# A change to a kernel

A Trainium2 kernel in Tile for eight cores. Each change is traced through the code before it is run; then its result is given, and at the end why.

## The kernel

This version passes the check below. Lines that stand in the diff are not repeated here, as marked.

~~~python
import concourse.bass as bass
from concourse import mybir
from concourse.masks import make_identity
ACT = mybir.ActivationFunctionType
ALU = mybir.AluOpType
AX = mybir.AxisListType
BF = mybir.dt.bfloat16
F32 = mybir.dt.float32
U32 = mybir.dt.uint32
HF = mybir.dt.float16
P = 125
T = 5
R = 8
NT = P * T
D = 128
FS = 512
# ... lines 17 to 23 stand in the diff
        "x": (X, None),
        "L0_gnn_h0": (X, None),
        "L0_ffn_W1s": (None, X),
        "L0_ffn_b1s": (X,),
        "L0_ffn_W1p": (X, None, None),
        "L0_ffn_b1p": (X, None),
        "L1_ffn_W1": (X, None, None),
        "L1_ffn_b1": (X, None),
    }
def kernel(tc, ins, outs):
    nc = tc.nc
    out = outs[0]
    adj = ins["adj"]
    y = ins["L0_gnn_y"]
    C = y.shape[1]
    PS = bass.MemoryType.PSUM
    with tc.tile_pool(name="c", bufs=1) as cp, \
         tc.tile_pool(name="w", bufs=2) as wp, \
         tc.tile_pool(name="ps", bufs=2, space=PS) as pp:
        def sb(shape, dt, name, tag=None):
            return cp.tile(shape, dt, name=name, tag=tag or name)
# ... lines 45 to 72 stand in the diff
        nc.vector.tensor_copy(ident16[:], ident[:])
        ident32 = sb([128, 128], F32, "ident32")
        nc.vector.tensor_copy(ident32[:], ident[:])
        rowsel = sb([128, 8], F32, "rowsel")
        nc.vector.tensor_reduce(rowsel[:], ident.rearrange("p (s c) -> p s c", c=16), AX.X, ALU.add)
        zero = sb([128, 512], BF, "zero")
        nc.gpsimd.memset(zero[:], 0.0)
        ones1 = sb([1, P], BF, "ones1")
        nc.vector.memset(ones1[:], 1.0)
        onec = sb([P, 1], BF, "onec")
        nc.vector.memset(onec[:], 1.0)
        cen = sb([128, 128], BF, "cen")
        nc.vector.tensor_scalar(cen[:], ident[:], -1.0 / D, None, ALU.add)
        onesr = sb([1, 128], BF, "onesr")
# ... lines 87 to 92 stand in the diff
        def ln_stats(src, k, nm):
            st = wp.tile([P, T, 6], F32, name="st" + nm, tag="st")
            mv = wp.tile([P, T, 2], F32, name="mv" + nm, tag="mv")
            for t in range(k):
                nc.vector.bn_stats(st[:, t, :], src[:, t, :])
                nc.vector.bn_aggr(mv[:, t, :], st[:, t, :])
            rs = wp.tile([P, T, 1], F32, name="rs" + nm, tag="rs")
            ve = wp.tile([P, T], F32, name="ve" + nm, tag="ve")
            nc.vector.tensor_scalar(ve[:, :k], mv[:, :k, 1], 1e-5, None, ALU.add)
            nc.gpsimd.tensor_tensor(rs[:, :k, 0], ve[:, :k], phalf[:, :k], ALU.pow)
            return mv, rs
# ... lines 104 to 141 stand in the diff
        for q in range(T):
            nc.tensor.transpose(yps[:, q, :P], ypo[:, q].rearrange("p a c -> p (a c)"), ident[:P, :P])
        yTo = sb([128, NT], BF, "yTo")
        nc.vector.tensor_copy(yTo.rearrange("c (t p) -> c t p", t=T), yps[:, :, :P])
# ... lines 146 to 226 stand in the diff
            n = k * P
            xT = wp.tile([128, 3 * P], HF, name="xT" + nm, tag="xT", bufs=2)
# ... lines 229 to 234 stand in the diff
            for t in range(k):
                nc.tensor.matmul(lps[:, t, :], xT[:, t * P:(t + 1) * P], wr32[:, layer * E:(layer + 1) * E],
                                 start=True, stop=(layer == 0))
                if layer == 1:
                    nc.tensor.matmul(lps[:, t, :], ones1[:], br[:], start=False, stop=True)
            lg = wp.tile([P, T, E], F32, name="lg" + nm, tag="lg")
            nc.vector.tensor_copy(lg[:, :k, :], lps[:, :k, :])
            mx = wp.tile([P, T, 8], F32, name="mx" + nm, tag="mx")
            ix = wp.tile([P, T, 8], U32, name="ix" + nm, tag="ix")
            for t in range(k):
                nc.vector.max(mx[:, t, :], lg[:, t, :])
                nc.vector.max_index(ix[:, t, :], mx[:, t, :], lg[:, t, :])
            ixf = wp.tile([P, T, 2], F32, name="ixf" + nm, tag="ixf")
            nc.vector.tensor_copy(ixf[:, :k, :], ix[:, :k, 0:2])
            g = wp.tile([P, T, E], F32, name="g" + nm, tag="g")
            o2 = wp.tile([P, T, E], F32, name="o2" + nm, tag="o2")
            io = iota8[:].unsqueeze(1).to_broadcast([P, k, E])
            nc.vector.tensor_tensor(g[:, :k, :], io, ixf[:, :k, 0:1].to_broadcast([P, k, E]), ALU.is_equal)
            nc.vector.tensor_tensor(o2[:, :k, :], io, ixf[:, :k, 1:2].to_broadcast([P, k, E]), ALU.is_equal)
            if layer == 0:
                w = wp.tile([P, T, 3], F32, name="w" + nm, tag="w")
                nc.vector.tensor_tensor(w[:, :k, 2], mx[:, :k, 0], mx[:, :k, 1], ALU.subtract)
                nc.scalar.activation(w[:, :k, 2], w[:, :k, 2], ACT.Tanh, scale=0.5)
                nc.vector.tensor_scalar(w[:, :k, 0], w[:, :k, 2], 0.5, 0.5, ALU.mult, ALU.add)
                nc.vector.tensor_scalar(w[:, :k, 1], w[:, :k, 2], -0.5, 0.5, ALU.mult, ALU.add)
                nc.vector.tensor_tensor(g[:, :k, :], g[:, :k, :], w[:, :k, 0:1].to_broadcast([P, k, E]), ALU.mult)
                nc.vector.tensor_tensor(o2[:, :k, :], o2[:, :k, :], w[:, :k, 1:2].to_broadcast([P, k, E]), ALU.mult)
                nc.vector.tensor_tensor(g[:, :k, :], g[:, :k, :], o2[:, :k, :], ALU.add)
            else:
                nc.vector.tensor_tensor(g[:, :k, :], g[:, :k, :], o2[:, :k, :], ALU.add)
                nc.vector.tensor_tensor(lg[:, :k, :], lg[:, :k, :], mx[:, :k, 0:1].to_broadcast([P, k, E]), ALU.subtract)
                nc.scalar.activation(lg[:, :k, :], lg[:, :k, :], ACT.Tanh, scale=0.5)
                nc.vector.tensor_scalar(o2[:, :k, :], lg[:, :k, :], -1.0, 1.0, ALU.mult, ALU.add)
                nc.vector.reciprocal(o2[:, :k, :], o2[:, :k, :])
                nc.vector.scalar_tensor_tensor(lg[:, :k, :], lg[:, :k, :], 1.0, o2[:, :k, :], ALU.add, ALU.mult)
                w = wp.tile([P, T, 3], F32, name="w" + nm, tag="w")
                nc.vector.tensor_reduce(w[:, :k, 0], lg[:, :k, :], AX.X, ALU.add)
                nc.vector.reciprocal(w[:, :k, 1], w[:, :k, 0])
                nc.vector.tensor_tensor(g[:, :k, :], g[:, :k, :], lg[:, :k, :], ALU.mult)
                nc.vector.tensor_tensor(g[:, :k, :], g[:, :k, :], w[:, :k, 1:2].to_broadcast([P, k, E]), ALU.mult)
            nb = E + 1 if layer == 0 else E
            gbf = wp.tile([P, T, E + 1], BF, name="gbf" + nm, tag="gbf")
            if layer == 0:
                nc.gpsimd.memset(gbf[:, :, E:E + 1], 1.0)
            nc.vector.tensor_copy(gbf[:, :k, :E], g[:, :k, :])
            gps = psA([E + 1, T, P + 3], BF, "gps" + nm)
            for t in range(k):
                nc.tensor.transpose(gps[:nb, t, :P], gbf[:, t, :nb], ident[:P, :P])
# ... lines 283 to 403 stand in the diff
~~~

## The check

Each version is built for the chip and then run in the instruction-level simulator with its race detector on. The run must end, and the outputs must be finite and agree with the reference within bounds. A version can fail by a data race, a semaphore race, a deadlock, NaN or inf, wrong values, a read of memory that it has not written, or a refusal by the build. The simulator fills memory that was never written with NaN and refuses most reads of bytes that still belong to an earlier tile. Tile gives a tile its slot at its first write; tiles of one tag take their slots in the order in which the code first writes them, while other ready work may be reordered; a deadlock over slots is found when the kernel is built. The race detector takes semaphore waits and drains, with what follows from them, as order. Queue order serves between TensorE's matmuls and transposes, except in the row-tile case below; on another engine it does not order a compute instruction's write after an earlier compute instruction's read, whatever the distance. It also counts as data races, when nothing orders them, two engines on one PSUM bank and 32-partition quadrant, reads included; two matmuls from different row tiles of one tiling mode into one bank and quadrant; and two Pool instructions in which different Q7 cores both read or both write the same 16 partitions, the cores being counted from each operand's start partition. A wait on an engine's compute instruction covers its earlier compute instructions. Most reads of SBUF or PSUM bytes last written under another tensor's name are refused, padding included.

## Change 1, to the kernel above

~~~diff
--- before.py
+++ after.py
@@ -17,7 +17,7 @@
 H1 = 256
 E = 8
 WC = FS + FS // R + H1
-GROUPS = ((0, 2), (2, 5))
+GROUPS = ((0, 3), (3, 5))
 def input_shard_spec():
     X = ("core_a", "core_b", "hbm")
     return {
@@ -45,28 +45,45 @@
         def psA(shape, dt, name):
             return pp.tile(shape, dt, name=name, tag="A")
         def psM(shape, dt, name):
-            return pp.tile(shape, dt, name=name, tag="M")
+            return pp.tile(shape, dt, name=name, tag="M", bufs=3)
+        NOSYNC = mybir.DependencyInfo(mybir.DependencyClass.NoSync, mybir.DependencyReason.DATA)
+        SYNC = mybir.DependencyInfo(mybir.DependencyClass.Sync, mybir.DependencyReason.DATA)
+        def after(inst, first, info=NOSYNC):
+            tc.add_manual_dep(inst.ins, first.ins.name, info, reason="issue order")
+        xj = sb([P, T, D], BF, "xj")
+        nc.sync.dma_start(out=xj[:], in_=ins["x"].rearrange("(t p) d -> p t d", t=T))
+        yl = sb([P, R * T, C], BF, "yl")
+        yv = y.rearrange("(k p) c -> p k c", p=P)
+        nc.sync.dma_start(out=yl[:, :16], in_=yv[:, :16])
         pid = nc.sync.partition_id()
         row0 = nc.sync.snap(pid * NT)
-        xo = sb([P, T, D], BF, "xo")
-        nc.sync.dma_start(out=xo[:], in_=ins["x"].rearrange("(t p) d -> p t d", t=T))
-        wq = sb([128, WC], BF, "wq")
-        nc.scalar.dma_start(out=wq[:, :FS], in_=ins["L0_ffn_W1p"][0])
-        nc.scalar.dma_start(out=wq[:, FS:FS + 64], in_=ins["L0_ffn_W1s"][:, :])
-        nc.scalar.dma_start(out=wq[:, FS + 64:], in_=ins["L1_ffn_W1"][0])
-        bq = sb([1, WC], BF, "bq")
-        nc.scalar.dma_start(out=bq[:, :FS], in_=ins["L0_ffn_b1p"][:, :])
-        nc.scalar.dma_start(out=bq[:, FS:FS + 64], in_=ins["L0_ffn_b1s"].rearrange("(o f) -> o f", o=1))
-        nc.scalar.dma_start(out=bq[:, FS + 64:], in_=ins["L1_ffn_b1"][:, :])
-        wr = sb([128, 2 * E], BF, "wr")
-        nc.scalar.dma_start(out=wr[:, :E], in_=ins["L0_ffn_Wr"][:, :])
-        nc.scalar.dma_start(out=wr[:, E:], in_=ins["L1_ffn_gate_w"][:, :])
-        br = sb([1, E], BF, "br")
-        nc.scalar.dma_start(out=br[:], in_=ins["L1_ffn_gate_b"].rearrange("(o f) -> o f", o=1))
-        yl = sb([P, R, T, C], BF, "yl")
-        nc.sync.dma_start(out=yl[:], in_=y.rearrange("(r t p) c -> p r t c", r=R, t=T))
         ylo = sb([P, T, C], BF, "ylo")
-        nc.sync.dma_start(out=ylo[:], in_=y[bass.ds(row0, NT), :].rearrange("(t p) c -> p t c", t=T))
+        for ta, tb in GROUPS:
+            nc.sync.dma_start(out=ylo[:, ta:tb], in_=y[bass.ds(row0 + ta * P, (tb - ta) * P), :]
+                              .rearrange("(p t) c -> p t c", t=tb - ta))
+        def load_rows(gi, r):
+            ta, tb = GROUPS[gi]
+            rc = wp.tile([P, 3, NT], BF, name="rc", tag="rc", bufs=8)
+            d = nc.sync.dma_start(out=rc[:, :tb - ta], in_=adj[bass.ds(row0 + ta * P, (tb - ta) * P), r * NT:(r + 1) * NT]
+                                  .rearrange("(p t) j -> p t j", t=tb - ta))
+            return rc, d
+        lead = [max(0, 256 - (tb - ta) * P) for ta, tb in GROUPS]
+        def load_cols(gi, r):
+            ta, tb = GROUPS[gi]
+            n = (tb - ta) * P + lead[gi]
+            bc = wp.tile([P, 3, NT], BF, name="bc", tag="rc", bufs=8)
+            bc = bc.rearrange("p a b -> p (a b)")[:, :T * n].rearrange("p (t i) -> p t i", t=T)
+            lo = ta * P - lead[gi]
+            d = nc.sync.dma_start(out=bc, in_=adj[r * NT:(r + 1) * NT, bass.ds(row0 + lo, n)]
+                                  .rearrange("(t p) i -> p t i", t=T))
+            return bc, d
+        queue = [("r", g, r) for g in range(len(GROUPS)) for r in range(R)] + [("c", g, r) for g in range(len(GROUPS)) for r in range(R)]
+        big = {}
+        def pump(upto):
+            while queue and len(big) < upto:
+                q = queue.pop(0)
+                big[q] = load_rows(*q[1:]) if q[0] == "r" else load_cols(*q[1:])
+        pump(2)
         ident = sb([128, 128], BF, "ident")
         make_identity(nc, ident[:])
         ident16 = sb([128, 128], HF, "ident16")
@@ -87,6 +104,8 @@
         nc.vector.memset(onesr[:], 1.0 / D)
         phalf = sb([P, T], F32, "phalf")
         nc.gpsimd.memset(phalf[:], -0.5)
+        gel = sb([1, P], BF, "gel")
+        nc.scalar.activation(gel[:], ones1[:], ACT.Gelu)
         iota8 = sb([P, E], F32, "iota8")
         nc.gpsimd.iota(iota8[:], pattern=[[1, E]], base=0, channel_multiplier=0,
                        allow_small_or_imprecise_dtypes=True)
@@ -104,38 +123,19 @@
         XA = D + 1
         xa0 = sb([P, T, XA], HF, "xa0")
         nc.gpsimd.memset(xa0[:, :, D:XA], 1.0)
-        mv, rs = ln_stats(xo, T, "0")
+        mv, rs = ln_stats(xj, T, "0")
         for t in range(T):
-            nc.vector.tensor_scalar(xa0[:, t, :D], xo[:, t, :], mv[:, t, 0:1], rs[:, t, 0:1],
+            xa_last = nc.vector.tensor_scalar(xa0[:, t, :D], xj[:, t, :], mv[:, t, 0:1], rs[:, t, 0:1],
                                     ALU.subtract, ALU.mult)
-        wps = psM([128, 1024], F32, "wps")
-        for a, b in ((0, 512), (512, WC)):
-            nc.tensor.matmul(wps[:, a:b], cen[:], wq[:, a:b], start=True, stop=False)
-            nc.tensor.matmul(wps[:, a:b], onesr[:], bq[:, a:b], start=False, stop=True)
-        wown = sb([128, WC], HF, "wown")
-        for a, b, c in ((0, FS, 4), (FS, FS + 64, 4), (FS + 64, WC, 2)):
-            nc.scalar.activation(wown[:, a:b].rearrange("d (c f) -> d c f", c=c),
-                                 wps[:, a:b].rearrange("d (f c) -> d c f", c=c), ACT.Copy)
-        wr32 = sb([128, 2 * E], F32, "wr32")
-        nc.vector.tensor_copy(wr32[:], wr[:])
-        wall = sb([128, R, WC], HF, "wall")
+        warm = psM([128, 512], F32, "warm")
+        for i in range(14):
+            nc.tensor.matmul(warm[:, :512], zero[:, :128], zero[:], start=True, stop=True)
         xall = sb([P, R, T * XA], HF, "xall", tag="xall")
-        with tc.collective(replica_groups=[list(range(R))], shared_outs=[wall[:], xall[:]], sems=2) as cc:
-            sx, sw = cc.sems
+        with tc.collective(replica_groups=[list(range(R))], shared_outs=[xall[:]], sems=1) as cc:
+            (sx,) = cc.sems
             nx = cc.remote_dma_broadcast_einops(xall[:], xa0.rearrange("p t d -> p (t d)"), remote_sem=sx,
                                                 repeat="R p f -> S p R f")
-            nw = cc.remote_dma_broadcast_einops(wall[:], wown[:], remote_sem=sw, repeat="R p f -> S p R f")
             cc.wait_inc(sx, nx, acquire=[xall[:]])
-            cc.wait_inc(sw, nw, acquire=[wall[:]])
-        wsh = sb([128, 4, R, FS // R // 4], HF, "wsh")
-        nc.gpsimd.tensor_copy(wsh[:], wall[:, :, FS:FS + 64].rearrange("d r (c f) -> d c r f", c=4))
-        wshf = wsh.rearrange("d c r f -> d (c r f)")
-        yT = sb([128, T, P], BF, "yT")
-        yps = psA([128, T, P + 3], BF, "yps")
-        for q in range(T):
-            nc.tensor.transpose(yps[:, q, :P], yl.rearrange("p r t c -> p (r t c)")[:, q * 128:(q + 1) * 128],
-                                ident[:P, :P])
-        nc.vector.tensor_copy(yT[:], yps[:, :, :P])
         ypo = sb([P, T, 8, C], BF, "ypo")
         nc.vector.tensor_copy(ypo[:], ylo[:].unsqueeze(2).to_broadcast([P, T, 8, C]))
         yps = psA([128, T, P + 3], BF, "yps")
@@ -146,81 +146,142 @@
         yr = sb([128, 8, NT], BF, "yr")
         for s8 in range(8):
             nc.vector.tensor_scalar(yr[:, s8, :], yTo[:], rowsel[:, s8:s8 + 1], None, ALU.mult)
+        yT = sb([128, T, P], BF, "yT")
+        def make_yT(a, b):
+            yps = psA([128, T, P + 3], BF, "yps")
+            for q in range(a, b):
+                nc.tensor.transpose(yps[:, q, :P], yl.rearrange("p k c -> p (k c)")[:, q * 128:(q + 1) * 128],
+                                    ident[:P, :P])
+            nc.scalar.activation(yT[:, a:b], yps[:, a:b, :P], ACT.Copy)
+        make_yT(0, 2)
+        def load_w1():
+            nc.sync.dma_start(out=wq[:, :FS], in_=ins["L0_ffn_W1p"][0])
+            nc.sync.dma_start(out=wq[:, FS:FS + 64], in_=ins["L0_ffn_W1s"][:, :])
+            nc.sync.dma_start(out=wq[:, FS + 64:], in_=ins["L1_ffn_W1"][0])
+            nc.sync.dma_start(out=bq[:, :FS], in_=ins["L0_ffn_b1p"][:, :])
+            nc.sync.dma_start(out=bq[:, FS:FS + 64], in_=ins["L0_ffn_b1s"].rearrange("(o f) -> o f", o=1))
+            nc.sync.dma_start(out=bq[:, FS + 64:], in_=ins["L1_ffn_b1"][:, :])
+            nc.sync.dma_start(out=wr[:, :E], in_=ins["L0_ffn_Wr"][:, :])
+            nc.sync.dma_start(out=wr[:, E:], in_=ins["L1_ffn_gate_w"][:, :])
+            nc.sync.dma_start(out=br[:], in_=ins["L1_ffn_gate_b"].rearrange("(o f) -> o f", o=1))
+        wq = sb([128, WC], BF, "wq")
+        bq = sb([1, WC], BF, "bq")
+        wr = sb([128, 2 * E], BF, "wr")
+        br = sb([1, E], BF, "br")
+        wown = sb([128, WC], HF, "wown")
+        wr32 = sb([128, 2 * E], F32, "wr32")
+        wall = sb([128, R, WC], HF, "wall")
+        wsh = sb([128, 4, R, FS // R // 4], HF, "wsh")
+        wshf = wsh.rearrange("d c r f -> d (c r f)")
+        def prepare_w1():
+            for lo, hi, parts in ((0, FS, ((0, FS, 4),)), (FS, WC, ((FS, FS + 64, 4), (FS + 64, WC, 2)))):
+                wps = psM([128, 512], F32, "wps")
+                nc.tensor.matmul(wps[:, :hi - lo], cen[:], wq[:, lo:hi], start=True, stop=False)
+                nc.tensor.matmul(wps[:, :hi - lo], onesr[:], bq[:, lo:hi], start=False, stop=True)
+                for a, b, c in parts:
+                    nc.scalar.activation(wown[:, a:b].rearrange("d (c f) -> d c f", c=c),
+                                         wps[:, a - lo:b - lo].rearrange("d (f c) -> d c f", c=c), ACT.Copy)
+            nc.vector.tensor_copy(wr32[:], wr[:])
+            with tc.collective(replica_groups=[list(range(R))], shared_outs=[wall[:]], sems=1) as cc:
+                (sw,) = cc.sems
+                nw = cc.remote_dma_broadcast_einops(wall[:], wown[:], remote_sem=sw, repeat="R p f -> S p R f")
+                cc.wait_inc(sw, nw, acquire=[wall[:]])
+            nc.gpsimd.tensor_copy(wsh[:], wall[:, :, FS:FS + 64].rearrange("d r (c f) -> d c r f", c=4))
+        w2p = sb([128, E, 4, D], BF, "w2p")
+        w2s = sb([128, 4, D], BF, "w2s")
+        b2 = sb([E + 1, D], BF, "b2")
+        v2 = sb([128, E, 2, D], BF, "v2")
+        b2b = sb([E, D], BF, "b2b")
+        gw = sb([128, 2, D], BF, "gw")
+        gwe = sb([P, D], BF, "gwe")
+        gb = sb([P, D], BF, "gb")
+        xo = sb([P, T, D], BF, "xo")
+        h0 = sb([P, T, D], BF, "h0")
+        x1 = sb([P, T, D], F32, "x1")
+        def load_w2():
+            for ta, tb in GROUPS:
+                for dst, src in ((xo, "x"), (h0, "L0_gnn_h0")):
+                    nc.sync.dma_start(out=dst[:, ta:tb], in_=ins[src][ta * P:tb * P, :]
+                                      .rearrange("(p t) d -> p t d", t=tb - ta))
+            nc.vector.scalar_tensor_tensor(x1[:], h0[:], 0.1, xo[:], ALU.mult, ALU.add)
+            nc.sync.dma_start(out=w2p[:], in_=ins["L0_ffn_W2p"].rearrange("e (f c) d -> f e c d", c=4))
+            nc.sync.dma_start(out=w2s[:], in_=ins["L0_ffn_W2s"].rearrange("(f c) d -> f c d", c=4))
+            nc.sync.dma_start(out=b2[:E, :], in_=ins["L0_ffn_b2p"][:, :])
+            nc.sync.dma_start(out=b2[E:E + 1, :], in_=ins["L0_ffn_b2s"].rearrange("(o f) -> o f", o=1))
+        def load_w3():
+            nc.sync.dma_start(out=gw[:], in_=ins["L1_gnn_weight"][0:256, :].rearrange("(a d) o -> d a o", a=2))
+            nc.sync.dma_start(out=gwe[:], in_=ins["L1_gnn_weight"][256:257, :].partition_broadcast(P))
+            nc.sync.dma_start(out=gb[:], in_=ins["L1_gnn_bias"].rearrange("(o f) -> o f", o=1).partition_broadcast(P))
+            nc.sync.dma_start(out=b2b[:], in_=ins["L1_ffn_b2"][:, :])
+            nc.sync.dma_start(out=v2[:], in_=ins["L1_ffn_W2"].rearrange("e (f c) d -> f e c d", c=2))
+        fillers = []
+        def fill(ns):
+            while ns > 0 and fillers:
+                try:
+                    ns -= next(fillers[0])
+                except StopIteration:
+                    fillers.pop(0)
+        def run(gen):
+            for gap in gen:
+                fill(gap)
+        def bank(gi, name):
+            tl = pp.tile([P, 512], F32, name=name, tag="S%d" % gi, bufs=1)
+            nc.tensor.matmul(tl[:], zero[:, :P], zero[:], start=True, stop=False, skip_group_check=True)
+            return tl
+        pump(3)
+        after(big[("r", 0, 2)][1], xa_last, SYNC)
+        nc.sync.dma_start(out=yl[:, 16:], in_=yv[:, 16:])
         at = sb([P, R * T, NT], BF, "at")
-        h0 = sb([P, T, D], BF, "h0")
-        nc.gpsimd.dma_start(out=h0[:], in_=ins["L0_gnn_h0"].rearrange("(t p) d -> p t d", t=T))
-        x1 = sb([P, T, D], F32, "x1")
-        nc.vector.scalar_tensor_tensor(x1[:], h0[:], 0.1, xo[:], ALU.mult, ALU.add)
-        S = pp.tile([P, 2, 512], F32, name="S", tag="S", bufs=1)
-        for b in range(2):
-            nc.tensor.matmul(S[:, b, :], zero[:, :P], zero[:], start=True, stop=False, skip_group_check=True)
-        nev = S[:, 1, 2 * XA:2 * XA + T]
-        Sv = [S[:, t // 3, (t % 3) * XA:(t % 3 + 1) * XA] for t in range(T)]
-        for r in range(R):
-            rc = wp.tile([P, T, NT], BF, name="rc", tag="rc", bufs=3)
-            nc.sync.dma_start(out=rc[:], in_=adj[bass.ds(row0, NT), r * NT:(r + 1) * NT]
-                              .rearrange("(t p) j -> p t j", t=T))
-            bc = wp.tile([P, T, NT], BF, name="bc", tag="bc", bufs=3)
-            nc.sync.dma_start(out=bc[:], in_=adj[r * NT:(r + 1) * NT, bass.ds(row0, NT)]
-                              .rearrange("(t p) i -> p t i", t=T))
-            for u in range(T):
-                k = r * T + u
-                aps = psA([P, T, P + 3], BF, "aps")
-                for t in range(T):
-                    nc.tensor.transpose(aps[:, t, :P], rc[:, t, u * P:(u + 1) * P], ident[:P, :P])
-                mps = psM([P, 1024], F32, "mps")
-                for a, b in ((0, 512), (512, NT)):
-                    nc.tensor.matmul(mps[:, a:b], yT[:, k // 8, :], yr[:, k % 8, a:b], start=True, stop=True)
-                nc.scalar.activation(at[:, k, :].rearrange("j (t p) -> j t p", t=T), aps[:, :, :P], ACT.Copy)
-                am = wp.tile([P, NT], BF, name="am", tag="am", bufs=4)
-                nc.vector.tensor_tensor(am[:], mps[:, :NT], at[:, k, :], ALU.mult)
-                for t in range(T):
-                    nc.tensor.matmul(Sv[t], am[:, t * P:(t + 1) * P], xall[:, r, u * XA:(u + 1) * XA],
-                                     start=False, stop=(k == R * T - 1), skip_group_check=True)
-                pr = wp.tile([P, NT], BF, name="pr", tag="pr", bufs=4)
-                eng = nc.vector if k % 3 == 2 else nc.gpsimd
-                eng.tensor_tensor(pr[:], at[:, k, :], bc[:, u, :], ALU.mult)
-                for t in range(T):
-                    nc.tensor.matmul(nev[:, t:t + 1], pr[:, t * P:(t + 1) * P], onec[:], start=False,
-                                     stop=(k == R * T - 1), skip_group_check=True)
-        w2p = sb([128, E, 4, D], BF, "w2p")
-        nc.gpsimd.dma_start(out=w2p[:], in_=ins["L0_ffn_W2p"].rearrange("e (f c) d -> f e c d", c=4))
-        w2s = sb([128, 4, D], BF, "w2s")
-        nc.gpsimd.dma_start(out=w2s[:], in_=ins["L0_ffn_W2s"].rearrange("(f c) d -> f c d", c=4))
-        b2 = sb([E + 1, D], BF, "b2")
-        nc.gpsimd.dma_start(out=b2[:E, :], in_=ins["L0_ffn_b2p"][:, :])
-        nc.gpsimd.dma_start(out=b2[E:E + 1, :], in_=ins["L0_ffn_b2s"].rearrange("(o f) -> o f", o=1))
-        v2 = sb([128, E, 2, D], BF, "v2")
-        nc.gpsimd.dma_start(out=v2[:], in_=ins["L1_ffn_W2"].rearrange("e (f c) d -> f e c d", c=2))
-        b2b = sb([E, D], BF, "b2b")
-        nc.gpsimd.dma_start(out=b2b[:], in_=ins["L1_ffn_b2"][:, :])
-        gw = sb([128, 2, D], BF, "gw")
-        nc.gpsimd.dma_start(out=gw[:], in_=ins["L1_gnn_weight"][0:256, :].rearrange("(a d) o -> d a o", a=2))
-        gwe = sb([P, D], BF, "gwe")
-        nc.gpsimd.dma_start(out=gwe[:], in_=ins["L1_gnn_weight"][256:257, :].partition_broadcast(P))
-        gb = sb([P, D], BF, "gb")
-        nc.gpsimd.dma_start(out=gb[:], in_=ins["L1_gnn_bias"].rearrange("(o f) -> o f", o=1).partition_broadcast(P))
-        rl = sb([P, T, 2], F32, "rl")
-        for b, (a, e) in enumerate(((0, 3), (3, 5))):
-            sv = S[:, b, :(e - a) * XA].rearrange("p (t d) -> p t d", d=XA)
-            nc.vector.tensor_scalar(rl[:, a:e, 0:1], sv[:, :, D:XA], 1e-12, None, ALU.max)
-        nc.vector.reciprocal(rl[:, :, 1], rl[:, :, 0])
-        nc.vector.tensor_scalar(rl[:, :, 1], rl[:, :, 1], 0.9, None, ALU.mult)
-        for t in range(T):
-            nc.vector.scalar_tensor_tensor(x1[:, t, :], Sv[t][:, :D], rl[:, t, 1:2], x1[:, t, :],
-                                           ALU.mult, ALU.add)
-        ne = sb([P, T], F32, "ne")
-        nc.vector.tensor_copy(ne[:], nev)
-        O = pp.tile([P, 2, 512], F32, name="O", tag="S", bufs=1)
-        for b in range(2):
-            nc.tensor.matmul(O[:, b, :], zero[:, :P], zero[:], start=True, stop=False, skip_group_check=True)
-        Ov = [O[:, t // 3, (t % 3) * D:(t % 3 + 1) * D] for t in range(T)]
+        Sb = {}
+        def phase1(gi, hooks):
+            ta, tb = GROUPS[gi]
+            k = tb - ta
+            n = k * P
+            kk = 512 // n
+            S = Sb[gi] = bank(gi, "S%d" % gi)
+            pend = []
+            def drain(keep):
+                while len(pend) > keep:
+                    js, am = pend.pop(0)
+                    for a, j in enumerate(js):
+                        for t in range(k):
+                            nc.tensor.matmul(S[:, t * XA:(t + 1) * XA], am[:, a * n + t * P:a * n + (t + 1) * P],
+                                             xall[:, j // T, (j % T) * XA:(j % T + 1) * XA],
+                                             start=False, stop=(j == R * T - 1), skip_group_check=True)
+            for i, j0 in enumerate(range(0, R * T, kk)):
+                js = list(range(j0, min(j0 + kk, R * T)))
+                if j0 in hooks:
+                    hooks[j0]()
+                pump(gi * R + j0 // T + 5)
+                aps = psA([P, kk * k, P + 3], BF, "aps")
+                for a, j in enumerate(js):
+                    rc = big[("r", gi, j // T)][0]
+                    u = j % T
+                    for t in range(k):
+                        nc.tensor.transpose(aps[:, a * k + t, :P], rc[:, t, u * P:(u + 1) * P], ident[:P, :P])
+                mps = psM([P, 512], F32, "mps")
+                for a, j in enumerate(js):
+                    nc.tensor.matmul(mps[:, a * n:(a + 1) * n], yT[:, j // 8, :], yr[:, j % 8, ta * P:tb * P],
+                                     start=True, stop=True, skip_group_check=True)
+                m = len(js)
+                dst = at[:, j0:j0 + m, ta * P:tb * P]
+                nc.scalar.activation(dst.rearrange("j a (t p) -> j a t p", p=P),
+                                     aps[:, :m * k, :P].rearrange("j (a t) p -> j a t p", t=k), ACT.Copy)
+                am = wp.tile([P, 512], BF, name="am", tag="am", bufs=10)
+                nc.vector.tensor_tensor(am[:, :m * n].rearrange("j (a i) -> j a i", i=n),
+                                        mps[:, :m * n].rearrange("j (a i) -> j a i", i=n), dst, ALU.mult)
+                pend.append((js, am))
+                drain(2 if gi or i >= 12 else 7)
+                yield m * k * 200
+            drain(0)
+            yield 100
         def normed_T(src, k, nm):
             mv, rs = ln_stats(src, k, nm)
-            xs = wp.tile([P, T, D], F32, name="xs" + nm, tag="xs")
+            xs = wp.tile([P, 3, D], F32, name="xs" + nm, tag="xs")
             for t in range(k):
                 nc.vector.tensor_scalar(xs[:, t, :], src[:, t, :], mv[:, t, 0:1], rs[:, t, 0:1],
                                         ALU.subtract, ALU.mult)
+            yield 5000
             tp = psA([128, 512], F32, "tp" + nm)
             for t in range(k):
                 nc.tensor.transpose(tp[:, t * P:(t + 1) * P], xs[:, t, :], ident32[:P, :P])
@@ -229,6 +290,7 @@
             nc.vector.tensor_scalar(xT[:, :n], tp[:, :n], 1.0, None, ALU.add)
             xT32 = wp.tile([128, 3 * P], F32, name="xT32" + nm, tag="xT32", bufs=2)
             nc.scalar.activation(xT32[:, :n], tp[:, :n], ACT.Copy)
+            yield 700
             return xT, xT32
         def route(xT, k, layer, nm):
             lps = psA([P, T, E], F32, "lps" + nm)
@@ -283,121 +345,186 @@
             gT = wp.tile([E + 1, T * P], BF, name="gT" + nm, tag="gT")
             nc.vector.tensor_copy(gT[:nb, :k * P].rearrange("p (t i) -> p t i", i=P), gps[:nb, :k, :P])
             return g, gT
-        def gelu_block(lhs, xT, n, hsz, nm):
-            h = wp.tile([128, 4 * hsz], HF, name="h" + nm, tag="h", bufs=4)
-            per = 512 // n if n <= 512 else 0
-            i = 0
-            while i < len(lhs):
-                m = min(len(lhs) - i, 2 * per)
-                hp = psM([128, 2, 512], F32, "hp" + nm)
-                for c in range(m):
-                    nc.tensor.matmul(hp[:, c // per, (c % per) * n:(c % per + 1) * n], lhs[i + c], xT[:, :n],
-                                     start=True, stop=True, skip_group_check=True)
-                src = hp[:, :m // per, :per * n]
-                dst = h[:, i * n:(i + m) * n].rearrange("p (b x) -> p b x", b=m // per)
-                nc.scalar.activation(dst, src, ACT.Gelu)
-                i += m
-            return h[:, :len(lhs) * n].rearrange("p (c n) -> p c n", n=n)
-        zall = sb([P, R, T * D], HF, "zall", tag="yr")
+        def feed(xT, xT32, k, layer, nm, src, acc, last=None):
+            n = k * P
+            per = 512 // n
+            if layer == 0:
+                units = [(wall[:, 0, :FS], [(0, w2p[:, 0])]), (wshf, [(-1, w2s)])]
+                units += [(wall[:, e, :FS], [(e, w2p[:, e])]) for e in range(1, E)]
+                units = [([w[:, c * 128:(c + 1) * 128] for c in range(4)], s2) for w, s2 in units]
+            else:
+                units = [([wall[:, e + c // 2, FS + 64 + (c % 2) * 128:FS + 64 + (c % 2) * 128 + 128] for c in range(4)],
+                          [(e, v2[:, e]), (e + 1, v2[:, e + 1])]) for e in range(0, E, 2)]
+            def first(lhs):
+                h = wp.tile([128, 4 * 375], HF, name="h" + nm, tag="h", bufs=3)
+                for i in range(0, 4, per):
+                    hp = psM([128, 512], F32, "hp" + nm)
+                    for c in range(per):
+                        nc.tensor.matmul(hp[:, c * n:(c + 1) * n], lhs[i + c], xT[:, :n],
+                                         start=True, stop=True, skip_group_check=True)
+                    nc.scalar.activation(h[:, i * n:(i + per) * n], hp[:, :per * n], ACT.Gelu)
+                return h
+            hs = [first(units[0][0])]
+            g, gT = route(xT32, k, layer, nm)
+            base = src
+            for i, (lhs, s2) in enumerate(units):
+                if i + 1 < len(units):
+                    hs.append(first(units[i + 1][0]))
+                yield 600 if layer == 0 else 300
+                h = hs.pop(0)
+                nch = 4 // len(s2)
+                for b, (e, w2) in enumerate(s2):
+                    yps = psA([P, 4, D], F32, "yps" + nm)
+                    for t in range(k):
+                        for c in range(nch):
+                            o = (b * nch + c) * n + t * P
+                            nc.tensor.matmul(yps[:, t, :], h[:, o:o + P], w2[:, c, :],
+                                             start=(c == 0), stop=(c == nch - 1 and e >= 0))
+                        if e < 0:
+                            nc.tensor.matmul(yps[:, t, :], gT[:, t * P:(t + 1) * P], b2[:], start=False, stop=True)
+                    if e < 0:
+                        nc.vector.tensor_tensor(acc, yps[:, :k, :], base, ALU.add)
+                    else:
+                        fin = last is not None and e == E - 1
+                        for t in range(k):
+                            nc.vector.scalar_tensor_tensor(last[:, t, :] if fin else acc[:, t, :], yps[:, t, :],
+                                                           g[:, t, e:e + 1], base[:, t, :], ALU.mult, ALU.add)
+                    base = acc
+                if layer == 1 and i == 0:
+                    bps = psA([P, 4, D], F32, "bps" + nm)
+                    for t in range(k):
+                        nc.tensor.matmul(bps[:, t, :], gT[:E, t * P:(t + 1) * P], b2b[:], start=True, stop=True)
+                    nc.vector.tensor_tensor(acc, bps[:, :k, :], acc, ALU.add)
+        zall = sb([P, R, T * D], HF, "zall")
         g2 = [zall[:, :, a * D:b * D] for a, b in GROUPS]
         x2 = sb([P, T, D], F32, "x2")
         x2n = sb([P, T, D], HF, "x2n")
-        cc2 = tc.collective(replica_groups=[list(range(R))], shared_outs=[zall[:]], sems=len(GROUPS))
-        with cc2 as cc:
-            for gi, (ta, tb) in enumerate(GROUPS):
-                k = tb - ta
-                n = k * P
-                nm = "a%d" % gi
-                xT, xT32 = normed_T(x1[:, ta:tb], k, nm)
-                g, gT = route(xT32, k, 0, nm)
-                acc = x2[:, ta:tb]
-                for e in range(-1, E):
-                    if e < 0:
-                        lhs = [wshf[:, c * 128:(c + 1) * 128] for c in range(4)]
-                        w2 = w2s
-                    else:
-                        lhs = [wall[:, e, c * 128:(c + 1) * 128] for c in range(4)]
-                        w2 = w2p[:, e]
-                    h = gelu_block(lhs, xT, n, 375, nm)
-                    yps = psA([P, T, D], F32, "yps" + nm) if k > 4 else psA([P, 4, D], F32, "yps" + nm)
-                    for t in range(k):
-                        if e < 0:
-                            nc.tensor.matmul(yps[:, t, :], gT[:, t * P:(t + 1) * P], b2[:], start=True, stop=False)
-                        for c in range(4):
-                            nc.tensor.matmul(yps[:, t, :], h[:, c, t * P:(t + 1) * P], w2[:, c, :],
-                                             start=(e >= 0 and c == 0), stop=(c == 3))
-                    if e < 0:
-                        nc.vector.tensor_tensor(acc, yps[:, :k, :], x1[:, ta:tb], ALU.add)
-                    else:
-                        for t in range(k):
-                            nc.vector.scalar_tensor_tensor(acc[:, t, :], yps[:, t, :], g[:, t, e:e + 1],
-                                                           acc[:, t, :], ALU.mult, ALU.add)
-                mv, rs = ln_stats(acc, k, "b%d" % gi)
+        rl = sb([P, T, 2], F32, "rl")
+        xqs = {}
+        def stage2(gi, cc):
+            ta, tb = GROUPS[gi]
+            k = tb - ta
+            n = k * P
+            nm = "a%d" % gi
+            sv = Sb[gi][:, :k * XA].rearrange("p (t d) -> p t d", d=XA)
+            nc.vector.tensor_scalar(rl[:, ta:tb, 0:1], sv[:, :, D:XA], 1e-12, None, ALU.max)
+            nc.vector.reciprocal(rl[:, ta:tb, 1], rl[:, ta:tb, 0])
+            nc.vector.tensor_scalar(rl[:, ta:tb, 1], rl[:, ta:tb, 1], 0.9, None, ALU.mult)
+            for t in range(k):
+                nc.vector.scalar_tensor_tensor(x1[:, ta + t, :], sv[:, t, :D], rl[:, ta + t, 1:2], x1[:, ta + t, :],
+                                               ALU.mult, ALU.add)
+            xT, xT32 = yield from normed_T(x1[:, ta:tb], k, nm)
+            acc = x2[:, ta:tb]
+            yield from feed(xT, xT32, k, 0, nm, x1[:, ta:tb], acc)
+            mv, rs = ln_stats(acc, k, "b%d" % gi)
+            for t in range(k):
+                nc.vector.tensor_scalar(x2n[:, ta + t, :], acc[:, t, :], mv[:, t, 0:1], rs[:, t, 0:1],
+                                        ALU.subtract, ALU.mult)
+            yield 4000
+            tp = psA([128, 4, 128], HF, "tq%d" % gi)
+            for t in range(k):
+                nc.tensor.transpose(tp[:, t, :P], x2n[:, ta + t, :], ident16[:P, :P])
+            xj2 = sb([128, n], HF, "xj%d" % gi)
+            nc.vector.tensor_copy(xj2.rearrange("d (p t) -> d t p", t=k), tp[:, :k, :P])
+            xq = sb([128, k, P], HF, "xq%d" % gi)
+            nc.scalar.activation(xq[:], tp[:, :k, :P], ACT.Copy)
+            yield 700
+            zp = psA([P, 4, D], F32, "zp%d" % gi)
+            for t in range(k):
+                nc.tensor.matmul(zp[:, t, :], xj2[:, t * P:(t + 1) * P], gw[:, 1, :], start=True, stop=True)
+            z = sb([P, k, D], HF, "z%d" % gi)
+            nc.scalar.activation(z[:], zp[:, :k, :], ACT.Copy)
+            ni = cc.remote_dma_broadcast_einops(g2[gi], z.rearrange("p t d -> p (t d)"),
+                                                remote_sem=cc.sems[gi], repeat="R p f -> S p R f")
+            cc.wait_inc(cc.sems[gi], ni, acquire=[g2[gi]])
+            xqs[gi] = xq
+        ne = sb([P, T], F32, "ne")
+        def diagonal(gi):
+            ta, tb = GROUPS[gi]
+            k = tb - ta
+            DG = pp.tile([P, 512], F32, name="DG%d" % gi, tag="DG", bufs=1)
+            for j in range(R * T):
+                pump((2 + gi) * R + j // T + 6)
+                bc = big[("c", gi, j // T)][0]
+                bv = bc[:, j % T, lead[gi]:].rearrange("j (p t) -> j t p", t=k)
                 for t in range(k):
-                    nc.vector.tensor_scalar(x2n[:, ta + t, :], acc[:, t, :], mv[:, t, 0:1], rs[:, t, 0:1],
-                                            ALU.subtract, ALU.mult)
-                tp = psA([128, 4, 128], HF, "tq%d" % gi)
-                for t in range(k):
-                    nc.tensor.transpose(tp[:, t, :P], x2n[:, ta + t, :], ident16[:P, :P])
-                xq = sb([128, k, P], HF, "xq%d" % gi)
-                nc.vector.tensor_copy(xq[:], tp[:, :k, :P])
-                zp = psA([P, 4, D], F32, "zp%d" % gi)
-                for t in range(k):
-                    nc.tensor.matmul(zp[:, t, :], xq[:, t, :], gw[:, 1, :], start=True, stop=True)
-                z = sb([P, k, D], HF, "z%d" % gi)
-                nc.scalar.activation(z[:], zp[:, :k, :], ACT.Copy)
-                ni = cc.remote_dma_broadcast_einops(g2[gi], z.rearrange("p t d -> p (t d)"),
-                                                    remote_sem=cc.sems[gi], repeat="R p f -> S p R f")
-                cc.wait_inc(cc.sems[gi], ni, acquire=[g2[gi]])
-                for t in range(k):
-                    nc.tensor.matmul(Ov[ta + t], xq[:, t, :], gw[:, 0, :], start=False, stop=False,
-                                     skip_group_check=True)
-        nc.vector.tensor_tensor(x2[:], x2[:], gb[:].unsqueeze(1).to_broadcast([P, T, D]), ALU.add)
-        for t in range(T):
-            nc.vector.scalar_tensor_tensor(x2[:, t, :], gwe[:], ne[:, t:t + 1], x2[:, t, :], ALU.mult, ALU.add)
-        for gi, (ta, tb) in enumerate(GROUPS):
-            fin = gi == len(GROUPS) - 1
-            for to in range(T):
-                for r in range(R):
-                    for t in range(ta, tb):
-                        nc.tensor.matmul(Ov[to], at[:, r * T + t, to * P:(to + 1) * P], g2[gi][:, r, (t - ta) * D:(t - ta + 1) * D],
-                                         start=False, stop=(fin and r == R - 1 and t == tb - 1), skip_group_check=True)
+                    nc.tensor.matmul(DG[:, t * P:(t + 1) * P], at[:, j, (ta + t) * P:(ta + t + 1) * P], bv[:, t, :],
+                                     start=(j == 0 and t == 0), stop=(j == R * T - 1), skip_group_check=True)
+                yield k * 66
+            dgm = wp.tile([P, 3, P], F32, name="dgm", bufs=1)
+            nc.vector.tensor_tensor(dgm[:, :k, :], DG[:, :k * P].rearrange("p (t i) -> p t i", i=P),
+                                    ident[:P, :P].unsqueeze(1).to_broadcast([P, k, P]), ALU.mult)
+            nc.vector.tensor_reduce(ne[:, ta:tb], dgm[:, :k, :], AX.X, ALU.add)
+        Ob = {}
+        def open_O(gi):
+            ta, tb = GROUPS[gi]
+            O = Ob[gi] = bank(gi, "O%d" % gi)
+            for t in range(tb - ta):
+                nc.tensor.matmul(O[:, t * D:(t + 1) * D], xqs[gi][:, t, :], gw[:, 0, :], start=False, stop=False,
+                                 skip_group_check=True)
+        def neighbours(gz, gi):
+            za, zb = GROUPS[gz]
+            ta, tb = GROUPS[gi]
+            O = Ob[gi]
+            for r in range(R):
+                for v in range(za, zb):
+                    for t in range(tb - ta):
+                        nc.tensor.matmul(O[:, t * D:(t + 1) * D], at[:, r * T + v, (ta + t) * P:(ta + t + 1) * P],
+                                         g2[gz][:, r, (v - za) * D:(v - za + 1) * D],
+                                         start=False, stop=(gz == len(GROUPS) - 1 and r == R - 1 and v == zb - 1),
+                                         skip_group_check=True)
+                    yield (tb - ta) * 66
+        def residual2(gi):
+            ta, tb = GROUPS[gi]
+            k = tb - ta
+            nc.vector.tensor_tensor(x2[:, ta:tb], x2[:, ta:tb], gb[:].unsqueeze(1).to_broadcast([P, k, D]), ALU.add)
+            for t in range(ta, tb):
+                nc.vector.scalar_tensor_tensor(x2[:, t, :], gwe[:], ne[:, t:t + 1], x2[:, t, :], ALU.mult, ALU.add)
         oall = sb([P, R, T * D], BF, "oall", tag="xall")
         og = [oall[:, :, a * D:b * D] for a, b in GROUPS]
         x3 = sb([P, T, D], F32, "x3")
         x4 = sb([P, T, D], BF, "x4")
-        cc3 = tc.collective(replica_groups=[list(range(R))], shared_outs=[oall[:]], sems=len(GROUPS))
-        with cc3 as cc:
-            for gi, (ta, tb) in enumerate(GROUPS):
-                k = tb - ta
-                n = k * P
-                nm = "d%d" % gi
-                acc = x3[:, ta:tb]
-                for t in range(k):
-                    nc.vector.tensor_tensor(acc[:, t, :], Ov[ta + t], x2[:, ta + t, :], ALU.add)
-                xT, xT32 = normed_T(acc, k, nm)
-                g, gT = route(xT32, k, 1, nm)
-                bps = psA([P, 4, D], F32, "bps" + nm)
-                for t in range(k):
-                    nc.tensor.matmul(bps[:, t, :], gT[:E, t * P:(t + 1) * P], b2b[:], start=True, stop=True)
-                nc.vector.tensor_tensor(acc, bps[:, :k, :], acc, ALU.add)
-                for e in range(0, E, 2):
-                    lhs = [wall[:, e + c // 2, FS + 64 + (c % 2) * 128:FS + 64 + (c % 2) * 128 + 128] for c in range(4)]
-                    h = gelu_block(lhs, xT, n, 375, nm)
-                    for ee in range(2):
-                        yps = psA([P, 4, D], F32, "yps" + nm)
-                        for t in range(k):
-                            for c in range(2):
-                                nc.tensor.matmul(yps[:, t, :], h[:, 2 * ee + c, t * P:(t + 1) * P], v2[:, e + ee, c, :],
-                                                 start=(c == 0), stop=(c == 1))
-                        fin = e + ee == E - 1
-                        for t in range(k):
-                            nc.vector.scalar_tensor_tensor(x4[:, ta + t, :] if fin else acc[:, t, :], yps[:, t, :],
-                                                           g[:, t, e + ee:e + ee + 1], acc[:, t, :], ALU.mult, ALU.add)
-                ni = cc.remote_dma_broadcast_einops(og[gi], x4[:, ta:tb].rearrange("p t d -> p (t d)"),
-                                                    remote_sem=cc.sems[gi], repeat="R p f -> S p R f")
-                cc.wait_inc(cc.sems[gi], ni, acquire=[og[gi]])
-        ov = out.rearrange("(r t p) d -> p r t d", r=R, t=T)
-        for gi, (ta, tb) in enumerate(GROUPS):
-            for t in range(ta, tb):
-                (nc.sync if t % 2 else nc.scalar).dma_start(out=ov[:, :, t, :], in_=oall[:, :, t * D:(t + 1) * D])
+        def stage4(gi, cc):
+            ta, tb = GROUPS[gi]
+            k = tb - ta
+            nm = "d%d" % gi
+            acc = x3[:, ta:tb]
+            for t in range(k):
+                nc.vector.tensor_tensor(acc[:, t, :], Ob[gi][:, t * D:(t + 1) * D], x2[:, ta + t, :], ALU.add)
+            xT, xT32 = yield from normed_T(acc, k, nm)
+            yield from feed(xT, xT32, k, 1, nm, acc, acc, x4[:, ta:tb])
+            ni = cc.remote_dma_broadcast_einops(og[gi], x4[:, ta:tb].rearrange("p t d -> p (t d)"),
+                                                remote_sem=cc.sems[gi], repeat="R p f -> S p R f")
+            cc.wait_inc(cc.sems[gi], ni, acquire=[og[gi]])
+            nc.sync.dma_start(out=out.rearrange("(r n) d -> r n d", r=R)[:, ta * P:tb * P, :]
+                              .rearrange("r (p t) d -> p r (t d)", t=k), in_=og[gi])
+        run(phase1(0, {4: load_w1, 8: lambda: make_yT(2, 5), 14: prepare_w1, 15: load_w2}))
+        load_w3()
+        with tc.collective(replica_groups=[list(range(R))], shared_outs=[zall[:]], sems=len(GROUPS)) as cc:
+            fillers.append(phase1(1, {}))
+            run(stage2(0, cc))
+            fill(1e9)
+            pump(22)
+            fillers.append(diagonal(0))
+            def mid():
+                open_O(0)
+                yield 100
+                yield from neighbours(0, 0)
+                yield from diagonal(1)
+            fillers.append(mid())
+            run(stage2(1, cc))
+        open_O(1)
+        run(neighbours(0, 1))
+        fill(1e9)
+        residual2(0)
+        residual2(1)
+        run(neighbours(1, 0))
+        fillers.append(neighbours(1, 1))
+        with tc.collective(replica_groups=[list(range(R))], shared_outs=[oall[:]], sems=len(GROUPS)) as cc:
+            s40, s41 = stage4(0, cc), stage4(1, cc)
+            def second():
+                for _ in s41:
+                    yield 500
+            fillers.append(second())
+            run(s40)
+            fill(1e9)
~~~

### Trace

1. The hunks in order.
- GROUPS becomes (0,3),(3,5).
- Tag M gets `bufs=3`. `after`, `xj`, `yl` as [P,40,C], grouped `ylo`, `load_rows`/`load_cols` on tag `rc` (8 slots) and `pump` appear. Weight loads leave the scalar queue.
- `gel` is added. `xo` becomes `xj`. `warm` is added. The collective is split (`xall` now, `wall` later).
- `make_yT`, `load_w1`, `prepare_w1`, `load_w2`, `load_w3`, the fillers, `bank` and `phase1` replace the main loop.
- `normed_T` becomes a generator. `feed` replaces `gelu_block`. `stage2`, `diagonal`, `open_O`, `neighbours`, `residual2` and `stage4` replace the tail.

2. PSUM: do the banks fit? A holds 2 slots; its widest tiles, `zp` [P,4,D] F32 and `tp` [128,512] F32 among them, are 2048 B each. M holds 3 slots of 512 F32. S0, S1 and DG hold one each. That is 2+3+1+1+1 = 8 banks, exactly what the Trainium skill's PSUM page gives.

3. Node order. Own rows are loaded `"(p t) j -> p t j"`, so tile t, partition p is local row ta·P + p·k + t. `ylo`, `xo` and `h0` use the same split; `xj`, `yl` and the column index stay natural. `yT` takes `yl` columns q·128, and T·128 = 640 over 40 blocks gives C = 16, eight blocks per q, matching `yT[:, j // 8]` and `yr[:, j % 8]`. For z the contracted index must be natural: `xj2.rearrange("d (p t) -> d t p", t=k)` puts (t,p) at p·k+t, so `zp` tile t holds natural rows. The own term uses `xq`, permuted like O. The output uses `"r (p t) d -> p r (t d)"`, the inverse. Orders agree.

4. Is `yl` read before it is written? `make_yT(0, 2)` reads columns 0 to 255, which is `yl[:, :16]`. The rest is loaded before `phase1`, and `make_yT(2, 5)` runs at j0 = 8, before j = 16 needs `yT[:, 2]`. Group 0 has n = 375, kk = 1, so hooks 4, 8, 14 and 15 are all met. `wq` is filled at 4 and used at 14.

5. Slots of `rc`: can a load wait on a reader written after it? Phase 1 of group 0 at r writes index r+4 and needs r−4 free, already read. Group 1 writes up to 12+r and needs 4+r: for r = 0 that is group 0's row 4; for r = 4 it is index 8, read at r = 0. `pump(22)` follows `fill(1e9)`, so phase 1 is finished; index 21 needs 13. In `diagonal(0)` at r = 3, index 24 needs 16, whose readers were j = 0 to 4. In `diagonal(1)`, index 31 needs 23, read by `diagonal(0)`. No wait points forward.

6. `load_cols` bounds: lead is 0 and 6. For group 1, n = 256, T·n = 1280 ≤ 1875, and lo = 369. `bc[:, j % T, 6:]` has 250 elements, starting at local column 375. For group 0, 5·375 = 1875 exactly. Every element that `bv` reads is loaded.

7. `diagonal`: `start=(j == 0 and t == 0)`. The first matmul clears the bank's bits; t = 1 at j = 0 finds its columns clear and overwrites; later ones add. All four quadrants are written with P = 125. Multiplying by `ident` and reducing gives sum_j at[j,i]·adj[j,i], the former `nev`. `ne` is F32.

8. S and O: `bank` zeroes the whole bank with `start=True`, then everything accumulates with `start=False`. 3·129 = 387 columns fit. O0 takes S0's slot only in `mid`, after `stage2(0)` wrote its reads of S0; O1 follows `stage2(1)`. In group 1's `mps` two `start=True` matmuls share a bank, but each is a single-matmul group, so clearing bits loses no data.

9. `h` has 3 slots, and each `feed` holds two across a yield. Could `stage4(0)` and `stage4(1)` hold four? At the first yield of 5000, `neighbours(1, 1)` consumes 16·132 = 2112, leaving 2888: six steps of 500. Those are two in `normed_T` and four in `feed`. The yield of 700 then finishes s41, before s40 writes its first h. At most two are live. `am`: pend reaches 8 of 10 slots.

10. `feed` arithmetic. Unit 0 is expert 0 with base `x1`; unit 1 is shared, closed by the `b2` matmul with `stop=True` (gT has 9 rows at layer 0); then experts 1 to 7. For layer 1 `o = (b*nch+c)*n + t*P` with nch = 2 picks chunks 0,1 and 2,3; `bps` is added once at i = 0; e = 7 writes `x4`. n = 250 gives per = 2, filling h in two trips. The sums match the earlier ones apart from order.

11. `after(big[("r", 0, 2)][1], xa_last, SYNC)`: could the sync queue block itself? `xa_last` needs `xj`, the first DMA there, and Pool's `phalf`; neither depends on the third row load. `gel` reads `ones1`, memset before it. `warm` is written and never read.

12. Moved DMAs: those on gpsimd now go on sync, which by the Trainium skill's DMA page may not cast. The passing code already loaded `x`, `adj`, `y` and W1 into BF through sync and scalar. The dtypes of `h0` and the W2 arrays are not printed; nothing shows a cast. Register-based addresses stay on sync, which made `row0`.

13. Collective reads: `neighbours(0, 0)` reads `g2[0]` inside the `with`, and `stage4` stores `og[gi]` there. Each follows its own `cc.wait_inc(..., acquire=[...])`, with one semaphore per group. `oall` still reuses `xall`'s slot, whose last readers, phase 1's drains, are written earlier. `wall` has its own collective, closed before `stage2`.

14. SBUF: the large items (`at` 50000, `rc` 30000, `wall` 13312, `am` 10240, `xall`, `zall`, `yr` about 10000 each, `h` 9000, `w2p` 8192) with the rest come to roughly 195 to 200 thousand bytes, some 10 KiB or more below 208 KiB.

15. Weighing: no fault follows from the printed lines. The riskiest access is the read of `g2[0]` inside the open collective; its `wait_inc` with `acquire` closes it. The slot order of `rc` and the limit of three `h` slots also hold. The forecast is that the version passes.

Verdict before the run: it passes the check (chance of passing: 80 in 100).

### Result

The version passed the check.

## Why change 1 passed

A near version produced NaN or inf:

~~~text
concourse.bass_interp.WorkerFailure: Worker process crashed during simulation: 1 (exit code 1), 2 (exit code 1), 3 (exit code 1), 4 (exit code 1), 5 (exit code 1), 6 (exit code 1), 7 (exit code 1), 8 (exit code 1)
Worker 1 raised bass_rust.NonfiniteError: yps_333 has 48000 nan elements, 100%
(The other workers' errors are in this exception's `raised`, and on stderr.)
~~~

From that version to this one:

~~~diff
--- before.py
+++ after.py
@@ -229,4 +229,7 @@
             nc.tensor.matmul(tl[:], zero[:, :P], zero[:], start=True, stop=False, skip_group_check=True)
             return tl
+        pump(3)
+        after(big[("r", 0, 2)][1], xa_last, SYNC)
+        nc.sync.dma_start(out=yl[:, 16:], in_=yv[:, 16:])
         at = sb([P, R * T, NT], BF, "at")
         Sb = {}
~~~

The weak place is `yl`, which now arrives in two parts. At the top only `yl[:, :16]` is loaded, and `make_yT(0, 2)` needs no more: its two transposes read flattened columns 0 to 255, which are 16 blocks of C = 16. `make_yT(2, 5)`, called at j0 = 8, reads columns 256 to 639, which are blocks 16 to 39. The only line that writes those is `nc.sync.dma_start(out=yl[:, 16:], in_=yv[:, 16:])`.

The near version lacks that line together with `pump(3)` and the `after(...)` edge. The other two cannot explain NaN: `phase1` calls `pump` itself, asking for 5 loads at its first block, and the `SYNC` edge from `xa_last` writes no data.

The message fits exactly. `yps_333` has 48000 NaN elements, 100%. `make_yT(2, 5)` transposes three blocks of 128 partitions by 125 columns, and 3 · 128 · 125 = 48000. The other tiles named plainly `yps` would have 80000 (the `ypo` transposes) or 32000 (`make_yT(0, 2)`); those in `feed` carry a suffix.

The deciding rule is the check's: never-written memory is filled with NaN. With the line in place, Tile makes the transposes wait for that DMA, and the run passes.

On a chip. No chip run of this version is shown, and a pass in the simulator leaves that open.

The trace in hindsight. Step 4 decided it: it split the reads of `yl` at column 256, saw that "The rest is loaded before `phase1`", and placed `make_yT(2, 5)` at j0 = 8, before j = 16 needs `yT[:, 2]`. One figure is false, in step 14: the printed SBUF tiles, each tag times its slots, sum to about 206 thousand bytes a partition, so the room below 208 KiB is about 6 KiB, not 10 KiB or more. The conclusion that they fit still holds.

Step 15 put the greatest risk on `g2[0]`; the near version broke at `yl`, which step 4 had closed without quoting the load. Step 12 rested on argument dtypes that are not printed, and step 14 on an estimated total. The pass settles both for the build: no DMA was refused as a cast, and SBUF had room. It also settles steps 5 and 9, since no deadlock over the `rc` or `h` slots was found.

To carry over. When a change splits one load into parts so that early consumers can start, check for each later consumer which elements it reads and that a written load covers every one of them before that read.
